# A change to a kernel

A Trainium2 kernel in raw Bass for eight cores. Each change is traced through the code before it is run; then its result is given, and at the end why.

## The inputs

From the reference program:

~~~python
kernel_name = 'mk_recurrent_d1_jaxref_2048_9d3a5e'
def setup_inputs(seed: int = 0):
    np.random.seed(seed)
    _w = jnp.asarray
    def _L0_attn_setup():
        import jax, jax.numpy as jnp
        import numpy as np
        D_HEAD = 64
        WINDOW = 64
        ROPE_BASE = 10000.0
        def _rope(x):
            L, d = (x.shape[-2], x.shape[-1])
            half = d // 2
            inv_freq = 1.0 / ROPE_BASE ** (jnp.arange(half, dtype=jnp.float32) / half)
            ang = jnp.arange(L, dtype=jnp.float32)[:, None] * inv_freq
            cos, sin = (jnp.cos(ang), jnp.sin(ang))
            x1, x2 = (x[..., :half], x[..., half:])
            return jnp.concatenate([x1 * cos - x2 * sin, x1 * sin + x2 * cos], axis=-1)
        key = jax.random.key(seed)
        ks = jax.random.split(key, 4)
        B, L, D, H = (4, 2048, 2048, 2048)
        nh = H // D_HEAD
        S = 16
        u = jax.random.normal(ks[0], (B, L, D), jnp.float32)
        Wqkv = jax.random.normal(ks[1], (3 * H, D), jnp.float32) / np.sqrt(D)
        bqkv = jnp.zeros((3 * H,), jnp.float32)
        Wo = jax.random.normal(ks[2], (D, H), jnp.float32) / np.sqrt(H)
        bo = jnp.zeros((D,), jnp.float32)
        sinks = jax.random.normal(ks[3], (nh, S, D_HEAD), jnp.float32) / np.sqrt(D_HEAD)
        return {'u': u, 'Wqkv': Wqkv, 'bqkv': bqkv, 'Wo': Wo, 'bo': bo, 'sinks': sinks}
    _L0_attn_in = _L0_attn_setup()
    def _L0_ffn_setup():
        import jax, jax.numpy as jnp
        import numpy as np
        HIDDEN = 2048
        INTER = 8192
        BATCH, LOCAL_SEQ = (2, 4096)
        key = jax.random.key(seed)
        k1, k2, k3 = jax.random.split(key, 3)
        h_shard = jax.random.normal(k1, (BATCH, LOCAL_SEQ, HIDDEN), dtype=jnp.float32)
        w_gate_up = jax.random.normal(k2, (2 * INTER, HIDDEN), dtype=jnp.float32) * 0.02
        w_down = jax.random.normal(k3, (HIDDEN, INTER), dtype=jnp.float32) * 0.02
        return {'h_shard': h_shard, 'w_gate_up': w_gate_up, 'w_down': w_down}
    _L0_ffn_in = _L0_ffn_setup()
    _d = {
        "L0_attn_u": _L0_attn_in["u"],
        "L0_attn_Wqkv": _L0_attn_in["Wqkv"],
        "L0_attn_bqkv": _L0_attn_in["bqkv"],
        "L0_attn_Wo": _L0_attn_in["Wo"],
        "L0_attn_bo": _L0_attn_in["bo"],
        "L0_attn_sinks": _L0_attn_in["sinks"],
        "L0_ffn_w_gate_up": _L0_ffn_in["w_gate_up"],
        "L0_ffn_w_down": _L0_ffn_in["w_down"],
    }
    _x0 = _d["L0_attn_u"]
    _d["L0_attn_u"] = jax.random.normal(jax.random.fold_in(jax.random.key(seed), 1), (2, 4096, 2048), dtype=_x0.dtype)
    del _x0
    return _d
~~~

## The kernel

This version passes the check below. Parts that the changes do not touch are left out, as marked.

~~~python
import numpy as np
from contextlib import ExitStack
import concourse.bass as bass
import concourse.mybir as mybir
from concourse.bass_utils import run_bass_kernel_spmd
F32 = mybir.dt.float32
BF16 = mybir.dt.bfloat16
AF = mybir.ActivationFunctionType
OP = mybir.AluOpType
B, L, D = 2, 4096, 2048
NCORE = 8
TOK = 1024
HALO = 64
EXT = TOK + 2 * HALO
NT = EXT // 128
DH = 64
NH = 32
NS = 16
NEG = 1.0e30
NQUAD = 8
UQ = 15
WIN = 208
LAG = 6
TURN = 4
NU = 128
NRING = 6
NGRP = 64
NBLK = 8
LAST_TICK = NU + LAG
M1, M3, M4, M7, M5, M2, M6 = range(7)
W_FFN = NQUAD * 6
W_OUT = W_FFN + NBLK * 24
W_ALL = W_OUT + 16
def w_group(i):
    return W_FFN + 24 * (i // 8) + 2 * (i % 8)
def w_down(b, op):
    return W_FFN + 24 * b + 16 + op
def build_program2():
    nc = bass.Bass("TRN2", target_bir_lowering=False)
    d_u = nc.dram_tensor("u_ext", [EXT, D], F32, kind="ExternalInput").ap()
    d_xt = nc.dram_tensor("x_feat", [D, TOK], F32, kind="ExternalInput").ap()
    d_wqkv = nc.dram_tensor("wqkv_pack", [48, 128, 2048], F32, kind="ExternalInput").ap()
    d_wo = nc.dram_tensor("wo_pack", [16, 128, 2048], F32, kind="ExternalInput").ap()
    d_wgu = nc.dram_tensor("wgu_pack", [128, 128, 2048], F32, kind="ExternalInput").ap()
    d_wd = nc.dram_tensor("wd_pack", [64, 128, 2048], F32, kind="ExternalInput").ap()
    d_bias = nc.dram_tensor("bias_pc", [128, 64], F32, kind="ExternalInput").ap()
    d_bv = nc.dram_tensor("bias_v", [1, 2048], F32, kind="ExternalInput").ap()
    d_sinkt = nc.dram_tensor("sinks_t", [128, 16 * NS], F32, kind="ExternalInput").ap()
    d_sinkn = nc.dram_tensor("sinks_n", [NS, 2048], F32, kind="ExternalInput").ap()
    d_ck = nc.dram_tensor("ck", [128, EXT], F32, kind="ExternalInput").ap()
    d_sk = nc.dram_tensor("sk", [128, EXT], F32, kind="ExternalInput").ap()
    d_masks = nc.dram_tensor("masks", [128, 4 * 128], F32, kind="ExternalInput").ap()
    d_ident = nc.dram_tensor("ident", [128, 128], F32, kind="ExternalInput").ap()
    d_consts = nc.dram_tensor("consts", [128, 4], F32, kind="ExternalInput").ap()
    d_out = nc.dram_tensor("out", [D, TOK], F32, kind="ExternalOutput").ap()
    d_oscr = nc.dram_tensor("o_scr", [16, 128, TOK], BF16, kind="Internal").ap()
    with ExitStack() as glob:
        eg = glob.enter_context
        def sem(name):
            return eg(nc.semaphore(name))
        base = 16512
        def at(name, off, shape, dt):
            return nc.alloc_sbuf_tensor_at(name, shape, dt, offset=base + off)
        O_XN, O_RING, O_CONST, O_S, O_T = 0, 36864, 61440, 69120, 93696
        O_SNAP, O_G, O_H, O_GSB, O_X = 103936, 110080, 118272, 134656, 200192
# ... lines 66 to 109 left out
        p_bf = [at(f"p_bf{i}", o_att + 52352 + 1024 * i, [128, 512], BF16) for i in range(6)]
        p_t = [at(f"p_t{i}", o_att + 58496 + 1024 * i, [128, 4, 128], BF16) for i in range(6)]
        o_buf = [at(f"o_buf{i}", O_X + 4096 + 2048 * i, [128, TOK], BF16) for i in range(2)]
        u_at = [O_S, O_S + 8192, o_att + 44160, o_att + 52352]
# ... lines 114 to 118 left out
        bank = [eg(nc.psum_tensor(f"bank{i}", [128, 512], F32)) for i in range(6)]
        sT = ExitStack()
        tbank = [sT.enter_context(nc.psum_tensor(f"tbank{i}", [128, 8, 128], BF16)) for i in range(2)]
        sT.close()
        bank += [eg(nc.psum_tensor(f"bank{i + 6}", [128, 512], F32)) for i in range(2)]
# ... lines 124 to 153 left out
        s_nm = sem("p_normed")
        s_tn = sem("p_turned")
        s_pt = sem("p_t_evicted")
        s_pv = sem("pv_done")
        s_oev = sem("o_evicted")
        s_ost = [sem(f"o_stored{i}") for i in range(2)]
        s_xs = sem("xsums_done")
# ... lines 161 to 196 left out
        NV = 5
        def span(w, part):
            return (HALO + 512 * part, 512) if w in (QA, QB) else (384 * part, 384)
        beside = [[] for _ in range(UQ * NQUAD)]
        step = 0
        for g, many in zip(range(1, NQUAD), (12, 17, 17, 17, 17, 16, 16)):
            first = 5 if g == 1 else 0
            for k in range(first, UQ):
                upto = many * (k + 1 - first) // (UQ - first)
                while step < sum((12, 17, 17, 17, 17, 16, 16)[:g - 1]) + upto:
                    beside[UQ * g + k].append(step)
                    step += 1
        assert step == NU - 16
        def ticks_at(q):
            k = NU - 16 + (q - 4) // 2
            return [k] if q >= 4 and q % 2 == 0 and k < LAST_TICK else []
        def early(i):
            return i < 6
# ... lines 215 to 223 left out
        def down_order(op):
            return ((M3, M6, M5, M4, M1, M7, M2) if op == 0 else
                    (M1, M3, M4, M6, M5, M2, M7) if op == 7 else (M3, M4, M6, M1, M5, M2, M7))
        def dws_order(op):
            return (M3, M4, M1, M7, M6) if op == 0 else (M1, M3, M4, M6, M7) if op == 7 else (M3, M4, M6, M1, M7)
        def ws_order(i):
            return (M1, M3, M4, M6, M7) if i >= 8 and i % 8 == 0 else (M1, M3, M4, M7, M6)
        def snap_order(op):
            return (M3, M6, M4) if op == 0 else (M3, M4, M6)
        def dsn_n(n, r):
            return 3 * n + snap_order(n % 8).index(r) + 1
        def acc_order(op):
            return ("12", "22", "11", "21") if op == 0 else ("22", "12", "21", "11")
        def acc_n(n, r):
            return 4 * n + acc_order(n % 8).index({M1: "22", M3: "12", M4: "21", M6: "11"}[r]) + 1
        def dp_n(b, op, r):
            return 7 * (8 * b + op) + down_order(op).index(r) + 1
        DONE = 7 * 8
        HS5, HS1, HS2, HA21, HA12 = range(5)
        def hs_n(j, x):
            return 5 * j + ((HA21, HS5, HS1, HS2, HA12) if j % 4 == 3 else (HS5, HS1, HS2, HA21, HA12)).index(x) + 1
        def g_part(op, x):
            return g_sb[:, 2 * op + (x in ("12", "22")), (512 if x in ("21", "22") else 0):][:, 0:512]
        def act_n(j, x):
            return 4 * j + {"12": 1, "11": 2, "21": 3, "22": 4}[x]
        def pool_h(j):
            return 2 * (j + 1) + 2 * min(j + 1, 3) - (j + 1) // 4
        def pool_h11(j):
            return pool_h(j) - (0 if j % 4 == 3 else 1)
        def pool_g(j, x):
            return pool_h(j - 1) + (1 if x == "11" else 2)
        def down_snaps(op):
            return (gate[2], gate[0], gate[1]) if op % 2 else (snap4, snap3, snap1)
        def load_u(s, i):
            if i >= 4:
                s.wait_ge(s_xn, i - 3)
            s.dma_start(out=u_buf[i % 4][:], in_=d_u[i * 128:(i + 1) * 128, :]).then_inc(s_u[i % 4], 16)
        def stage_q(s, g, h):
            if h == 0:
                s.wait_ge(s_comb, 5 * g + (4 if g == 0 else 2))
                if g >= 2:
                    s.wait_ge(s_sc, 16 * (g - 1))
                if g <= 1:
                    s.wait_ge(s_zst, 3)
            for half in range(2):
                lo = 64 * h + half * 32
                s.dma_start(out=q_bd[g % 2][lo:lo + 32, :, :, 64 * h:64 * h + 64],
                            in_=st_q[half][64 * h:64 * h + 64, :].rearrange("p (n q) -> p n q", n=16)
                            ).then_inc(s_qst[g % 2], 16)
        def stage_k(s, g, h):
            if h == 0:
                s.wait_ge(s_comb, 5 * g + 5)
                if g >= 2:
                    s.wait_ge(s_sc, 16 * (g - 1))
            for half in range(2):
                lo = 64 * h + half * 32
                s.dma_start(out=k_f[g % 2][lo:lo + 32, :, :, 0:128],
                            in_=st_k[half][64 * h:64 * h + 64, :].rearrange("p (t c) -> p t c", t=NT)
                            ).then_inc(s_kst[g % 2], 16)
        def load_vb(s, g):
            if g >= 2:
                s.wait_ge(s_vev, NV * (g - 1))
            s.dma_start(out=vb[g % 2][:], in_=d_bv[:, 256 * g:256 * g + 256].to_broadcast([128, 256])
                        ).then_inc(s_vb[g % 2], 16)
        def copy_sinks(s, g):
            if g >= 2:
                s.wait_ge(s_pv, 16 * (g - 1))
            if g <= 1:
                s.wait_ge(s_zero, 1)
                s.wait_ge(s_msk, 48)
            s.dma_start(out=e_lo[g % 2][0:NS, :, :],
                        in_=sinkn[:, g * 256:(g + 1) * 256].unsqueeze(1).to_broadcast([NS, 8, 256])
                        ).then_inc(s_e[g % 2], 16)
            s.dma_start(out=e_hi[g % 2][112:128, :, :],
                        in_=sinkn[:, g * 256:(g + 1) * 256].unsqueeze(1).to_broadcast([NS, 8, 256])
                        ).then_inc(s_e[g % 2], 16)
        def copy_e(s, g):
            s.wait_ge(s_vev, NV * (g + 1))
            s.dma_start(out=e_lo[g % 2][16:80, :, :], in_=v_t[g % 2][0:64, 1:9, :]).then_inc(s_e[g % 2], 16)
            s.dma_start(out=e_hi[g % 2][48:112, :, :], in_=v_t[g % 2][64:128, 0:8, :]).then_inc(s_e[g % 2], 16)
        def store_o(s, c):
            s.wait_ge(s_oev, 8 * (c + 1))
            s.dma_start(out=d_oscr[c], in_=o_buf[c % 2][:]).then_inc(s_ost[c % 2], 16)
        def tick_sync(s, k):
            if k >= LAG + 9 and (k - LAG - 9) % 8 == 0:
                store_o(s, (k - LAG - 9) // 8)
        def run_sync(s):
# ... lines 311 to 344 left out
            for q in range(7 * NBLK):
                for k in ticks_at(q):
                    tick_sync(s, k)
                    if k == NU - 15:
                        copy_e(s, NQUAD - 1)
            store_o(s, 15)
# ... lines 351 to 391 left out
        def rope_sum(p, g, m, is_q, part):
            lo, ln = (512 * part, 512) if is_q else (384 * part, 384)
            st = st_q if is_q else st_k
            r = rot[4 * (m % 2):4 * (m % 2) + 4]
            p.wait_ge(s_rope, 2 * (m + 1))
            if g >= 1:
                p.wait_ge((s_qst if is_q else s_kst)[(g - 1) % 2], 64 * ((g - 1) // 2 + 1))
            p.tensor_tensor(st[0][:, lo:lo + ln], r[0][:, 0:ln], r[2][:, 0:ln], OP.subtract)
            p.tensor_tensor(st[1][:, lo:lo + ln], r[1][:, 0:ln], r[3][:, 0:ln], OP.add).then_inc(s_comb, 1)
        def lay_sinks(p, g):
            if g == 0:
                p.wait_ge(s_msk, 48)
            if g >= 2:
                p.wait_ge(s_sc, 16 * (g - 1))
            p.tensor_copy(k_f[g % 2][:, :, :, 128:144],
                          sinkt[:, 2 * g:2 * g + 2, :].unsqueeze(2).to_broadcast([128, 2, NT, NS])
                          ).then_inc(s_ks, 1)
        def norm_p(p, k):
            if 0 <= k - 1 < NU:
                u = k - 1
                p.wait_ge(s_rc, u + 1)
                p.tensor_tensor(p_bf[u % 6][:, 0:WIN], p_bf[u % 6][:, 0:WIN],
                                rinv[u % 3][:, 0:1].to_broadcast([128, WIN]), OP.mult)
                p.tensor_tensor(p_bf[u % 6][:, 304:512], p_bf[u % 6][:, 304:512],
                                rinv[u % 3][:, 1:2].to_broadcast([128, WIN]), OP.mult).then_inc(s_nm, 1)
# ... lines 417 to 443 left out
        def down_pool(p, b, op):
            n = 8 * b + op
            sn6, sn3, sn4 = down_snaps(op)
            second, third = ((sn6, OP.subtract), (sn4, OP.add)) if op == 0 else ((sn4, OP.add), (sn6, OP.subtract))
            p.wait_ge(s_dsn, 3 * n + 2)
            p.tensor_tensor(sn3[:], sn3[:], second[0][:], second[1]).then_inc(s_de, 1)
            p.wait_ge(s_dsn, 3 * n + 3)
            p.wait_ge(s_de, 3 * n + 1)
            p.tensor_tensor(sn3[:], sn3[:], third[0][:], third[1]).then_inc(s_de, 1)
            p.wait_ge(s_acc, acc_n(n, M1))
            p.wait_ge(s_de, 3 * n + 2)
            p.tensor_tensor(g_part(op, "22"), g_part(op, "22"), sn3[:], OP.add).then_inc(s_de, 1)
        def down_finish(p, op):
            n = 8 * (NBLK - 1) + op
            p.wait_ge(s_acc, 4 * n + 4)
            p.wait_ge(s_de, 3 * n + 3)
            p.tensor_tensor(g_part(op, "11"), g_part(op, "11"), g_part(op, "22"), OP.add).then_inc(s_gs, 1)
            p.wait_ge(s_gs, 3 * op + 1)
            p.tensor_tensor(g_part(op, "11"), g_part(op, "11"), g_part(op, "12"), OP.subtract).then_inc(s_gs, 1)
            p.wait_ge(s_gs, 3 * op + 2)
            p.tensor_tensor(g_part(op, "22"), g_part(op, "22"), g_part(op, "21"), OP.subtract).then_inc(s_gs, 1)
# ... lines 465 to 534 left out
        def turn_x(t, i):
            t.wait_ge(s_xn, i + 1)
            for hf in range(2):
                if i >= 1:
                    t.wait_ge(s_xt, 2 * (i - 1) + hf + 1)
                for kc in range(8):
                    c = (8 * hf + kc) * 128
                    ins = t.transpose(tbank[hf][:, kc, :], xn_bf[i % 2][:, c:c + 128], ident[:])
                ins.then_inc(s_tr, 1)
        def proj(t, n):
# ... lines 545 to 583 left out
        def values(t, u):
            g, pp, x = u // 16, (u // 8) % 2, u % 8
            cols = slice(pp * 128, (pp + 1) * 128)
            t.wait_ge(s_pt, u + 1)
            if u >= 2:
                t.wait_ge(s_oev, u - 1)
            if x == 0:
                t.wait_ge(s_vev, NV * (g + 1))
                t.wait_ge(s_e[g % 2], 64 * (g // 2 + 1))
            pt, o = p_t[u % 6], bank[6 + u % 2]
            t.matmul(o[:, 0:128], v_t[g % 2][:, x, cols], pt[:, 0, :], start=True, stop=False)
            t.matmul(o[:, 0:128], e_lo[g % 2][0:80, x, cols], pt[0:80, 1, :], start=False, stop=True)
            t.matmul(o[:, 128:256], v_t[g % 2][:, x + 1, cols], pt[:, 3, :], start=True, stop=False)
            t.matmul(o[:, 128:256], e_hi[g % 2][:, x, cols], pt[:, 2, :], start=False,
                     stop=True).then_inc(s_pv, 1)
        def turn_p(t, u):
            t.wait_ge(s_nm, u + 1)
            if u >= 2:
                t.wait_ge(s_pt, u - 1)
            else:
                t.wait_ge(s_xt, 2 * NT)
            for x in range(4):
                ins = t.transpose(tbank[u % 2][:, 4 + x, :], p_bf[u % 6][:, 128 * x:128 * x + 128], ident[:])
            ins.then_inc(s_tn, 1)
        def tick_tensor(t, k):
            if k < NU:
                scores(t, k)
            if 0 <= k - TURN < NU:
                turn_p(t, k - TURN)
            if 0 <= k - LAG:
                values(t, k - LAG)
# ... lines 615 to 633 left out
            elif r in (M3, M4):
                if i % 2 == 1 and early(i - 1):
                    t.wait_ge(s_dv, names[i - 1, "g12" if r == M3 else "g21"])
                elif i % 2 == 1:
                    t.wait_ge(s_act, act_n(i // 2, "12" if r == M3 else "21"))
                else:
                    t.wait_ge(s_dv, names[i - 1, "h12" if r == M3 else "h21"])
            elif r == M6:
                t.wait_ge(s_dv, names[i - 1, "c22"])
            if r in (M7, M5, M2):
                t.wait_ge(s_snap, 3 * i + {M7: 1, M5: 2, M2: 3}[r])
            for kc in range(8):
                ins = t.matmul(bank[bk][:], wt[:, kc * 128:(kc + 1) * 128], x[:, kc, :],
                               start=(first and kc == 0), stop=(kc == 7), skip_group_check=True)
            ins.then_inc(s_p, 1)
        def down(t, b, op):
            n, w, j = 8 * b + op, w_down(b, op), 4 * b + 3
            t.wait_ge(s_w[w % NRING], 16 * (w // NRING + 1))
            wt = ring[w % NRING]
            half = slice(512 * (op % 2), 512 * (op % 2) + 512)
            odd, even = hid[:, 1:8:2, :], hid[:, 0:8:2, :]
            set4 = 4 * (1 - op % 2)
            for r in down_order(op):
                bk, ws, x = {M1: (0, wsum[0][:, half], hs1[:]), M3: (1, wsum[1][:, half], even[:, :, 0:512]),
                             M4: (2, wsum[2][:, half], odd[:, :, 512:1024]),
                             M7: (3, wsum[3][:, half], odd[:, :, 0:512]),
                             M5: (1, wt[:, 1536:2048], hs5[:]), M2: (2, wt[:, 0:512], hs2[:]),
                             M6: (3, wsum[4][:, half], even[:, :, 512:1024])}[r]
                first = r in (M1, M3, M4, M6)
                if r in (M1, M3, M4, M7, M6):
                    t.wait_ge(s_dws, 5 * n + dws_order(op).index(r) + 1)
                if first and op >= 2:
                    t.wait_ge(s_acc, acc_n(n - 2, r))
                elif first and op == 1:
                    t.wait_ge(s_dv, names[2 * j + 1, {M1: "c11", M3: "h12", M4: "h21", M6: "c22"}[r]])
                elif first and n == 0:
                    t.wait_ge(s_ex, NU)
                    t.wait_ge(s_oev, NU)
                elif first:
                    t.wait_ge(s_acc, acc_n(n - 2, r))
                if r in (M5, M2, M7):
                    t.wait_ge(s_dsn, dsn_n(n, {M5: M3, M2: M4, M7: M6}[r]))
                if op == 0 and r not in (M3, M4):
                    t.wait_ge(s_hs, 5 * j)
                elif op == 0:
                    t.wait_ge(s_hp, pool_h(j - 1))
                for kc in range(4):
                    if op == 0 and kc == 3:
                        if r == M3:
                            t.wait_ge(s_hp, pool_h11(j))
                        elif r == M4:
                            t.wait_ge(s_dv, names[2 * j + 1, "h22"])
                        else:
                            t.wait_ge(s_hs, hs_n(j, {M5: HS5, M1: HS1, M2: HS2, M7: HA12, M6: HA21}[r]))
                    xk = ha21[:] if r == M6 and kc == 3 else x[:, kc, :]
                    ins = t.matmul(bank[set4 + bk][:], ws[:, kc * 128:(kc + 1) * 128], xk,
                                   start=(first and kc == 0), stop=(kc == 3), skip_group_check=True)
                ins.then_inc(s_dp, 1)
        def outproj(t, oc):
            w = W_OUT + oc
            t.wait_ge(s_w[w % NRING], 16 * (w // NRING + 1))
            t.wait_ge(s_osb, 16)
            for hf in range(2):
                n = 2 * oc + hf
                if n >= 4:
                    t.wait_ge(s_r, n - 3)
                else:
                    t.wait_ge(s_acc, 4 * 8 * NBLK)
                for kc in range(16):
                    ins = t.matmul(bank[n % 4][:], ring[w % NRING][:, kc * 128:(kc + 1) * 128],
                                   o_sb[:, kc, hf * 512:(hf + 1) * 512], start=(kc == 0), stop=(kc == 15))
                ins.then_inc(s_op, 1)
        def run_tensor(t):
            t.wait_ge(s_id, 16)
            turn_x(t, 0)
            turn_x(t, 1)
            turn_x(t, 2)
            proj(t, 0)
            proj(t, 1)
            turn_x(t, 3)
            turn_x(t, 4)
            proj(t, 2)
            proj(t, 3)
            turn_x(t, 5)
            proj(t, 4)
            proj(t, 5)
            turn_x(t, 6)
            proj(t, 6)
            turn_x(t, 7)
            proj(t, 7)
            proj(t, 8)
            turn_x(t, 8)
            for n in range(9, UQ):
                proj(t, n)
            for n in range(UQ, UQ * NQUAD):
                proj(t, n)
                for k in beside[n]:
                    tick_tensor(t, k)
            for b in range(NBLK):
                for i in range(8 * b, 8 * b + 8):
                    for r in range(7):
                        product(t, i, r)
                        for k in ticks_at(7 * i + r):
                            tick_tensor(t, k)
                for op in range(8):
                    down(t, b, op)
            for oc in range(16):
                outproj(t, oc)
        def norm_stats(v, i):
            v.wait_ge(s_u[i % 4], 16 * (i // 4 + 1))
            for x in range(4):
                v.bn_stats(stats[:, i % 2, 6 * x:6 * x + 6], u_buf[i % 4][:, 512 * x:512 * (x + 1)])
            v.drain()
            v.bn_aggr(mv[:, i, :], stats[:, i % 2, :]).then_inc(s_mv, 1)
        def norm_apply(v, i):
            v.wait_ge(s_std, i + 1)
            v.reciprocal(rstd[:, i:i + 1], std[:, i:i + 1])
            v.drain()
            if i >= 2:
                v.wait_ge(s_tr, 2 * (i - 1))
            v.tensor_scalar(xn_bf[i % 2][:], u_buf[i % 4][:], mv[:, i, 0:1], rstd[:, i:i + 1],
                            OP.subtract, OP.mult).then_inc(s_xn, 1)
        def rotate(v, n):
            g, w, part = unit[n]
            lo, ln = span(w, part)
            second = w in (QB, KB)
            m = (qk_upto[n] - 1) // 2
            r = rot[4 * (m % 2) + (2 if second else 0):]
            if w in (QA, QB):
                ct, st = cq_t[:, 512 * part:512 * part + 512], sq_t[:, 512 * part:512 * part + 512]
                b = bias[:, 4 * g + w:4 * g + w + 1]
            else:
                ct, st = ck_t[:, lo:lo + ln], sk_t[:, lo:lo + ln]
                b = bias[:, 4 * g + w:4 * g + w + 1]
            if second:
                ct, st = st, ct
            v.wait_ge(s_mm, n + 1)
            if m >= 2:
                v.wait_ge(s_comb, m - 1)
            v.scalar_tensor_tensor(r[0][:, 0:ln], bank[n % 4][:, 0:ln], b, ct, OP.add, OP.mult)
            v.scalar_tensor_tensor(r[1][:, 0:ln], bank[n % 4][:, 0:ln], b, st, OP.add,
                                   OP.mult).then_inc(s_rope, 1)
        def evict_v(v, n):
            g, w, part = unit[n]
            nt = min(2, NT - 2 * part)
            v.wait_ge(s_mm, n + 1)
            v.wait_ge(s_vb[g % 2], 16 * (g // 2 + 1))
            if g >= 2:
                v.wait_ge(s_pv, 16 * (g - 1))
            v.tensor_tensor(v_t[g % 2][:, 2 * part:2 * part + nt, :],
                            bank[n % 4][:, 0:256 * nt].rearrange("p (t c) -> p t c", t=nt),
                            vb[g % 2][:].unsqueeze(1).to_broadcast([128, nt, 256]), OP.add).then_inc(s_vev, 1)
        def tick_vector(v, k):
            if k < NU:
                x = k % 8
                v.wait_ge(s_sc, k + 1)
                mk = slice(0, 2) if x == 0 else slice(2, 4) if x == 7 else slice(1, 3)
                sb = bank[4 + k % 2]
                edge = bass.AP(tensor=sb[:].tensor, offset=0, ap=[[512, 128], [WIN, 2], [144, 2], [1, 64]])
                v.tensor_tensor(edge, edge, masks[:, mk, :, :], OP.add).then_inc(s_mk, 1)
                v.wait_ge(s_mk, k + 1)
                if k >= 3:
                    v.wait_ge(s_ex, k - 2)
                v.tensor_reduce(nmax[k % 3][:], sb[:, 0:2 * WIN].rearrange("p (e c) -> p e c", e=2),
                                mybir.AxisListType.X, OP.min).then_inc(s_mx, 1)
        def recip_vector(v, k):
            if 0 <= k - 1 < NU:
                u = k - 1
                v.wait_ge(s_ex, u + 1)
                if u >= 3:
                    v.wait_ge(s_nm, u - 2)
                v.reciprocal(rinv[u % 3][:], rsum[u % 3][:]).then_inc(s_rc, 1)
        def weight_sum(v, i, x):
            n1, n2 = ring[w_group(i) % NRING], ring[(w_group(i) + 1) % NRING]
            b11, b21, b12, b22 = n1[:, 0:1024], n1[:, 1024:2048], n2[:, 0:1024], n2[:, 1024:2048]
            in0, in1, op = [(b11, b22, OP.add), (b12, b22, OP.subtract), (b21, b11, OP.subtract),
                            (b21, b22, OP.add), (b11, b12, OP.add)][x]
            for w in (w_group(i), w_group(i) + 1):
                v.wait_ge(s_w[w % NRING], 16 * (w // NRING + 1))
            if i >= 1 and i % 8 == 0:
                v.wait_ge(s_dp, dp_n(i // 8 - 1, 7, (M1, M3, M4, M7, M6)[x]))
            elif i >= 1:
                v.wait_ge(s_p, 7 * (i - 1) + (M1, M3, M4, M7, M6)[x] + 1)
            else:
                v.wait_ge(s_comb, 5 * NQUAD)
            v.tensor_tensor(wsum[x][:], in0, in1, op).then_inc(s_ws, 1)
        def down_wsum(v, b, op, r):
            wt = ring[w_down(b, op) % NRING]
            b11, b21, b12, b22 = [wt[:, 512 * k:512 * k + 512] for k in range(4)]
            x, in0, in1, f = {M1: (0, b11, b22, OP.add), M3: (1, b12, b22, OP.subtract),
                              M4: (2, b21, b11, OP.subtract), M7: (3, b21, b22, OP.add),
                              M6: (4, b11, b12, OP.add)}[r]
            v.wait_ge(s_w[w_down(b, op) % NRING], 16 * (w_down(b, op) // NRING + 1))
            if op >= 2:
                v.wait_ge(s_dp, dp_n(b, op - 2, r))
            else:
                v.wait_ge(s_p, 7 * (8 * b + 7) + r + 1)
            half = slice(512 * (op % 2), 512 * (op % 2) + 512)
            v.tensor_tensor(wsum[x][:, half], in0, in1, f).then_inc(s_dws, 1)
        def next_wsum(v, b, op, r):
            if op + 1 < 8:
                down_wsum(v, b, op + 1, r)
            elif b + 1 < NBLK:
                weight_sum(v, 8 * b + 8, (M1, M3, M4, M7, M6).index(r))
        def hid_parts(j):
            c = j % 4
            return (hid[:, 2 * c, 0:512], hid[:, 2 * c + 1, 0:512],
                    hid[:, 2 * c, 512:1024], hid[:, 2 * c + 1, 512:1024])
        def hid_sums(v, j):
            c = j % 4
            h11, h12, h21, h22 = hid_parts(j)
            if c == 0 and j >= 4:
                v.wait_ge(s_dp, DONE * (j // 4))
            if j == 0:
                v.wait_ge(s_e[0], 64 * 4)
                v.wait_ge(s_e[1], 64 * 4)
                v.wait_ge(s_kst[1], 64 * 4)
                v.wait_ge(s_tr, 2 * NT)
            v.wait_ge(s_dv, names[2 * j + 1, "c22"])
            v.wait_ge(s_hp, pool_h11(j))
            v.tensor_tensor(hs5[:, c, :], h11, h12, OP.add).then_inc(s_hs, 1)
            v.wait_ge(s_hp, pool_h(j))
            v.tensor_tensor(hs1[:, c, :], h11, h22, OP.add).then_inc(s_hs, 1)
            v.tensor_tensor(hs2[:, c, :], h21, h22, OP.add).then_inc(s_hs, 1)
            v.wait_ge(s_hs, hs_n(j, HS2))
            v.tensor_tensor(h21, h11, h21, OP.subtract).then_inc(s_hs, 1)
            v.wait_ge(s_hs, hs_n(j, HS5))
            v.tensor_tensor(h12, h12, h22, OP.subtract).then_inc(s_hs, 1)
        def last_sums_a(v, j):
            h11, h12, h21, h22 = hid_parts(j)
            if j == 3:
                v.wait_ge(s_ex, NU)
            v.wait_ge(s_hp, pool_h11(j))
            v.wait_ge(s_dv, names[2 * j + 1, "h21"])
            v.tensor_tensor(ha21[:], h11, h21, OP.subtract).then_inc(s_hs, 1)
            v.tensor_tensor(hs5[:, 3, :], h11, h12, OP.add).then_inc(s_hs, 1)
        def last_sums_b(v, j):
            h11, h12, h21, h22 = hid_parts(j)
            v.wait_ge(s_dv, names[2 * j + 1, "c22"])
            v.wait_ge(s_act, act_n(j, "22"))
            v.tensor_tensor(h22, snap1[:], gate[3][:], OP.mult).then_inc(s_dv, 1)
            v.wait_ge(s_dv, names[2 * j + 1, "h22"])
            v.tensor_tensor(hs1[:, 3, :], h11, h22, OP.add).then_inc(s_hs, 1)
            v.tensor_tensor(hs2[:, 3, :], h21, h22, OP.add).then_inc(s_hs, 1)
            v.wait_ge(s_hs, hs_n(j, HS5))
            v.tensor_tensor(h12, h12, h22, OP.subtract).then_inc(s_hs, 1)
        def down_add(v, b, op, x):
            n = 8 * b + op
            bk, r = {"22": (0, M1), "12": (1, M5), "21": (2, M2), "11": (3, M7)}[x]
            g, pb = g_part(op, x), bank[4 * (1 - op % 2) + bk]
            v.wait_ge(s_dp, dp_n(b, op, r))
            if n == 0:
                v.wait_ge(s_pv, NU)
                v.wait_ge(s_oev, NU)
            if b == 0:
                v.tensor_copy(g, pb[:]).then_inc(s_acc, 1)
            else:
                v.wait_ge(s_acc, 4 * (n - 7))
                if x == "22":
                    v.wait_ge(s_de, 3 * (n - 7))
                v.tensor_tensor(g, g, pb[:], OP.add).then_inc(s_acc, 1)
        def down_vector(v, b, op):
            if op == 0:
                steps = (M3, M4, "12", M6, "22", M1, "11", M7, "21")
            elif op == 6:
                steps = (M1, M3, "22", M4, "12", M6, "21", "11", M7)
            elif op == 7:
                steps = (M1, M3, M4, "22", "12", "21", "11", M6, M7)
            else:
                steps = (M3, M4, "22", M6, "12", M1, "21", "11", M7)
            for x in steps:
                if x in (M1, M3, M4, M6, M7):
                    next_wsum(v, b, op, x)
                else:
                    down_add(v, b, op, x)
        def group_vector(v, i, r):
            j, up = i // 2, i % 2 == 1
            a, bb, c, d = bank[0], bank[1], bank[2], bank[3]
            half = 2 * (j % 4)
            if r in (M1, M3, M4, M7) and (i + 1) % 8:
                weight_sum(v, i + 1, (M1, M3, M4, M7).index(r))
            if r in (M3, M4, M7) and (i + 1) % 8 == 0:
                for x in {M3: (M3,), M4: (M4, M1), M7: (M7,)}[r]:
                    down_wsum(v, i // 8, 0, x)
            if r == M4 and not up and i % 8:
                hid_sums(v, j - 1)
            if r in (M5, M2):
                sn, bk, lo, ch, x1, x2 = (snap3, bb, 0, 1, "12", "11") if r == M5 else \
                                         (snap1, c, 512, 0, "21", "22")
                if up and j % 4 == 0:
                    v.wait_ge(s_dp, DONE * (j // 4))
                v.wait_ge(s_sn, 2 * i + 2)
                v.wait_ge(s_p, 7 * i + r + 1)
                v.tensor_tensor(sn[:], sn[:], bk[:], OP.subtract).then_inc(s_dv, 1)
                if up:
                    gt = gate[1 if x1 == "12" else 2]
                    if early(i):
                        v.wait_ge(s_dv, names[i - 1, "g" + x1])
                    else:
                        v.wait_ge(s_act, act_n(j, x1))
                    v.tensor_tensor(hid[:, half + ch, lo:lo + 512], bk[:], gt[:], OP.mult).then_inc(s_dv, 1)
            if r == M6 and i % 8 == 7:
                down_wsum(v, i // 8, 0, M6)
                last_sums_a(v, j)
            if r in (M5, M6):
                sn, bk, x = (snap3, a, "11") if r == M5 else (snap1, d, "22")
                v.wait_ge(s_dv, names[i, "t" if r == M5 else "u"])
                if r == M6:
                    v.wait_ge(s_p, 7 * i + M6 + 1)
                v.tensor_tensor(sn[:], bk[:], sn[:], OP.add).then_inc(s_dv, 1)
                if not up and early(i):
                    x1, gt, bk2 = ("12", gate[1], bb) if r == M5 else ("21", gate[2], c)
                    v.wait_ge(s_act, act_n(j, x1))
                    v.tensor_tensor(gt[:], gt[:], bk2[:], OP.mult).then_inc(s_dv, 1)
                if r == M6 and (i + 1) % 8:
                    weight_sum(v, i + 1, 4)
                if r == M6 and i % 8 == 7:
                    last_sums_b(v, j)
        def run_vector(v):
            a11, a22 = xn[:, 0:8, HALO:HALO + 512], xn[:, 8:16, HALO + 512:HALO + 1024]
            a12, a21 = xn[:, 8:16, HALO:HALO + 512], xn[:, 0:8, HALO + 512:HALO + 1024]
            for i in range(5):
                norm_stats(v, i)
                norm_apply(v, i)
            v.wait_ge(s_tab, 32)
            v.tensor_scalar(cq_t[:], ck_t[:, HALO:HALO + TOK], -0.125, None, OP.mult)
            v.tensor_scalar(sq_t[:], sk_t[:, HALO:HALO + TOK], -0.125, None, OP.mult).then_inc(s_cq, 1)
            v.wait_ge(s_cst, 16)
            rotate(v, 0)
            rotate(v, 1)
            norm_stats(v, 5)
            norm_apply(v, 5)
            v.wait_ge(s_cq, 1)
            rotate(v, 2)
            rotate(v, 3)
            norm_stats(v, 6)
            norm_apply(v, 6)
            rotate(v, 4)
            rotate(v, 5)
            norm_stats(v, 7)
            norm_apply(v, 7)
            evict_v(v, 6)
            norm_stats(v, 8)
            norm_apply(v, 8)
            evict_v(v, 7)
            evict_v(v, 8)
            for n in range(9, 13):
                rotate(v, n)
            evict_v(v, 13)
            evict_v(v, 14)
            v.wait_ge(s_msk, 48)
            for n in range(UQ, UQ * NQUAD):
                g, k = n // UQ, n % UQ
                for x in beside[n]:
                    recip_vector(v, x)
                    tick_vector(v, x)
                if is_v[n]:
                    evict_v(v, n)
                else:
                    rotate(v, n)
                if g == NQUAD - 1 and k == 10:
                    v.tensor_tensor(xs1[:], a11, a22, OP.add).then_inc(s_xs, 1)
                if g == NQUAD - 1 and k == 11:
                    v.tensor_tensor(xs2[:], a21, a22, OP.add).then_inc(s_xs, 1)
                if g == NQUAD - 1 and k == 12:
                    v.tensor_tensor(xs5[:], a11, a12, OP.add).then_inc(s_xs, 1)
                if g == NQUAD - 1 and k >= 13:
                    for x in range(3 * (k - 13), min(5, 3 * (k - 13) + 3)):
                        weight_sum(v, 0, x)
            v.wait_ge(s_mm, UQ * NQUAD)
            v.wait_ge(s_xs, 3)
            v.tensor_tensor(a12, a12, a22, OP.subtract).then_inc(s_xs, 1)
            v.tensor_tensor(a21, a21, a11, OP.subtract).then_inc(s_xs, 1)
            for b in range(NBLK):
                for i in range(8 * b, 8 * b + 8):
                    for r in range(7):
                        for k in ticks_at(7 * i + r):
                            recip_vector(v, k)
                        group_vector(v, i, r)
                        for k in ticks_at(7 * i + r):
                            tick_vector(v, k)
                for op in range(8):
                    down_vector(v, b, op)
            for oc in range(16):
                for hf in range(2):
                    n = 2 * oc + hf
                    cols = slice(hf * 512, (hf + 1) * 512)
                    v.wait_ge(s_op, n + 1)
                    v.wait_ge(s_sg, oc + 1)
                    if oc >= 3:
                        v.wait_ge(s_out[oc % 3], 32 * (oc // 3))
                    v.scalar_tensor_tensor(r_buf[oc % 3][:, cols], bank[n % 4][:], bias[:, 48 + oc:49 + oc],
                                           g_sb[:, oc, cols], OP.add, OP.mult).then_inc(s_r, 1)
                    v.wait_ge(s_x[oc % 3], 16 * (oc // 3 + 1))
                    v.wait_ge(s_r, n + 1)
                    v.tensor_tensor(r_buf[oc % 3][:, cols], r_buf[oc % 3][:, cols], x_buf[oc % 3][:, cols],
                                    OP.add).then_inc(s_add, 1)
        def root(sc, i):
            sc.wait_ge(s_mv, i + 1)
            sc.activation(std[:, i:i + 1], mv[:, i, 1:2], AF.Sqrt, bias=consts[:, 0:1]).then_inc(s_std, 1)
        def evict_x(sc, i):
            for hf in range(2):
                sc.wait_ge(s_tr, 2 * i + hf + 1)
                sc.activation(xn[:, 8 * hf:8 * hf + 8, i * 128:(i + 1) * 128], tbank[hf][:],
                              AF.Copy).then_inc(s_xt, 1)
        def evict_p(sc, u):
            sc.wait_ge(s_tn, u + 1)
            if u >= 6:
                sc.wait_ge(s_pv, u - 5)
            sc.activation(p_t[u % 6][:], tbank[u % 2][:, 4:8, :], AF.Copy).then_inc(s_pt, 1)
        def tick_scalar(sc, k):
            if 0 <= k - TURN - 1 < NU:
                evict_p(sc, k - TURN - 1)
            if 0 <= k - LAG:
                u = k - LAG
                c, x = u // 8, u % 8
                sc.wait_ge(s_pv, u + 1)
                if c >= 2 and x == 0:
                    sc.wait_ge(s_ost[c % 2], 16 * (c // 2))
                src = bank[6 + u % 2][:, 0:256].rearrange("p (e h q) -> p e h q", e=2, h=2)
                for h in range(2):
                    dst = o_buf[c % 2][64 * h:64 * h + 64, 128 * x:128 * x + 128]
                    ins = sc.activation(dst.rearrange("p (e q) -> p e q", e=2),
                                        src[64 * h:64 * h + 64, :, h, :], AF.Copy)
                ins.then_inc(s_oev, 1)
            if k < NU:
                sb = bank[4 + k % 2]
                sc.wait_ge(s_mx, k + 1)
                if k >= 6:
                    sc.wait_ge(s_tn, k - 5)
                else:
                    sc.wait_ge(s_zero, 1)
                if k >= 3:
                    sc.wait_ge(s_rc, k - 2)
                sc.activation(p_bf[k % 6][:, 0:WIN], sb[:, 0:WIN], AF.Exp, bias=nmax[k % 3][:, 0:1],
                              scale=-1.0, accum_out=rsum[k % 3][:, 0:1])
                sc.activation(p_bf[k % 6][:, 304:512], sb[:, WIN:2 * WIN], AF.Exp, bias=nmax[k % 3][:, 1:2],
                              scale=-1.0, accum_out=rsum[k % 3][:, 1:2]).then_inc(s_ex, 1)
        def group_scalar(sc, i, r):
            j, up = i // 2, i % 2 == 1
            if r in (M1, M3, M4):
                sn = {M1: snap1, M3: snap3, M4: snap4}[r]
                x = {M1: "22", M3: "11"}.get(r)
                sc.wait_ge(s_p, 7 * i + r + 1)
                if i == 0:
                    sc.wait_ge(s_comb, 5 * NQUAD)
                elif i % 8 == 0:
                    sc.wait_ge(s_de, 3 * (i - 1))
                elif r == M4:
                    sc.wait_ge(s_sn, 2 * i - 1)
                elif not up:
                    sc.wait_ge(s_hp, pool_h(j - 1) if r == M1 else pool_h11(j - 1))
                elif early(i):
                    sc.wait_ge(s_hp, pool_g(j, x))
                else:
                    sc.wait_ge(s_act, act_n(j, x))
                sc.activation(sn[:], bank[{M1: 0, M3: 1, M4: 2}[r]][:], AF.Copy).then_inc(s_snap, 1)
            if not up and r in (M5, M2):
                x, gt, bk = ("12", gate[1], bank[1]) if r == M5 else ("21", gate[2], bank[2])
                sc.wait_ge(s_dv, names[i, "t" if r == M5 else "u"])
                if j >= 1:
                    sc.wait_ge(s_dv, names[i - 1, "h12" if r == M5 else "h21"])
                if i % 8 == 0 and j >= 1:
                    sc.wait_ge(s_de, 3 * i)
                if j == 0:
                    sc.wait_ge(s_qst[1], 64 * 4)
                    sc.wait_ge(s_kst[1], 64 * 4)
                gated(sc, i, x, gt, bk)
            if not up and r in (M5, M6):
                x, gt, sn = ("11", gate[0], snap3) if r == M5 else ("22", gate[3], snap1)
                sc.wait_ge(s_dv, names[i, "c" + x])
                if j >= 1:
                    sc.wait_ge(s_hp, pool_h11(j - 1) if x == "11" else pool_h(j - 1))
                if i % 8 == 0 and j >= 1 and x == "22":
                    sc.wait_ge(s_dv, names[i - 1, "h22"])
                gated(sc, i, x, gt, sn)
        def down_scalar(sc, b, op):
            n, j = 8 * b + op, 4 * b + 3
            sn6, sn3, sn4 = down_snaps(op)
            for r in snap_order(op):
                sn, bk = {M3: (sn3, 1), M4: (sn4, 2), M6: (sn6, 3)}[r]
                sc.wait_ge(s_dp, dp_n(b, op, r))
                if op >= 2:
                    sc.wait_ge(s_de, 3 * (n - 1))
                elif r == M3:
                    sc.wait_ge(s_hp, pool_h11(j))
                elif r == M4:
                    sc.wait_ge(s_dv, names[2 * j + 1, "h22"])
                else:
                    sc.wait_ge(s_dv, names[2 * j + 1, "h21"])
                    sc.wait_ge(s_sn, 2 * (2 * j + 1) + 1)
                sc.activation(sn[:], bank[4 * (1 - op % 2) + bk][:], AF.Copy).then_inc(s_dsn, 1)
        def gated(sc, i, x, gt, src):
            if early(i):
                n = act_n(i // 2, x)
                sc.activation(gt[:], src[:], AF.Tanh, scale=0.5).then_inc(s_th, 1)
                sc.wait_ge(s_th, n)
                sc.activation(gt[:], gt[:], AF.Identity, scale=0.5, bias=consts[:, 1:2]).then_inc(s_act, 1)
            else:
                sc.activation(gt[:], src[:], AF.Silu).then_inc(s_act, 1)
        def run_scalar(sc):
            sc.wait_ge(s_eps, 16)
            sc.activation(warm[:], consts[:, 0:1], AF.Sqrt)
            for i in range(NT):
                root(sc, i)
                evict_x(sc, i)
            for n in range(UQ, UQ * NQUAD):
                for k in beside[n]:
                    tick_scalar(sc, k)
            for b in range(NBLK):
                for i in range(8 * b, 8 * b + 8):
                    for r in range(7):
                        group_scalar(sc, i, r)
                        for k in ticks_at(7 * i + r):
                            tick_scalar(sc, k)
                for op in range(8):
                    down_scalar(sc, b, op)
            for oc in range(16):
                sc.wait_ge(s_gs, 3 * (oc // 2 + 1))
                sc.activation(g_sb[:, oc, :], g_sb[:, oc, :], AF.Silu).then_inc(s_sg, 1)
        block.sync(run_sync)
        block.gpsimd(run_gpsimd)
        block.tensor(run_tensor)
        block.vector(run_vector)
        block.scalar(run_scalar)
        return nc
def _pack(w):
    n = w.shape[0] // 128
    return np.ascontiguousarray(w.reshape(n, 128, 16, 128).transpose(0, 3, 2, 1)).reshape(n, 128, 2048)
def _prep_inputs(L0_attn_u, L0_attn_Wqkv, L0_attn_bqkv, L0_attn_Wo, L0_attn_bo,
                 L0_attn_sinks, L0_ffn_w_gate_up, L0_ffn_w_down):
    u = np.ascontiguousarray(L0_attn_u, dtype=np.float32)
    Wqkv = np.asarray(L0_attn_Wqkv, dtype=np.float32)
    bqkv = np.asarray(L0_attn_bqkv, dtype=np.float32)
    Wo = np.asarray(L0_attn_Wo, dtype=np.float32)
    bo = np.asarray(L0_attn_bo, dtype=np.float32)
    sinks = np.asarray(L0_attn_sinks, dtype=np.float32)
    Wgu = np.asarray(L0_ffn_w_gate_up, dtype=np.float32)
    Wd = np.asarray(L0_ffn_w_down, dtype=np.float32)
    rows = []
    for g in range(8):
        a = np.array([64 * (4 * g + 2 * a + h) + p for h in range(2) for p in range(32) for a in range(2)])
        rows += [a, a + 32, 2048 + a, 2048 + a + 32,
                 4096 + 256 * g + np.arange(128), 4096 + 256 * g + 128 + np.arange(128)]
    rows = np.stack(rows)
    wqkv_pack = _pack(Wqkv[rows.reshape(-1)])
    wo_pack = _pack(Wo)
    order = []
    for j in range(32):
        order += [2 * j, 2 * j + 1, 64 + 2 * j, 64 + 2 * j + 1]
    wgu_pack = np.ascontiguousarray(_pack(Wgu)[order])
    wd_pack = np.ascontiguousarray(
        Wd.reshape(8, 2, 128, 8, 4, 2, 128).transpose(3, 0, 6, 1, 5, 4, 2)).reshape(64, 128, 2048)
    bias_pc = np.zeros((128, 64), np.float32)
    for g in range(8):
        for w in range(4):
            bias_pc[:, 4 * g + w] = bqkv[rows[6 * g + w]]
    bias_pc[:, 48:64] = bo.reshape(16, 128).T
    sinks_t = np.ascontiguousarray(sinks.reshape(16, 2, NS, DH).transpose(1, 3, 0, 2)).reshape(128, 16 * NS)
    sinks_n = np.ascontiguousarray(sinks.transpose(1, 0, 2)).reshape(NS, 2048)
    ident = np.eye(128, dtype=np.float32)
    consts = np.broadcast_to(np.array([1e-5, 0.5, 0.0, 0.0], np.float32), (128, 4)).copy()
    _lg = np.float32(np.log(10000.0))
    _ex = (np.arange(32, dtype=np.float32) / np.float32(32)).astype(np.float32)
    inv32 = (np.float32(1.0) / np.exp((_ex * _lg).astype(np.float32)
             .astype(np.float64)).astype(np.float32)).astype(np.float32)
    def rope_tables(pos):
        ang = (inv32[:, None] * pos.astype(np.float32)).astype(np.float32)
        c = np.cos(ang.astype(np.float64)).astype(np.float32)
        sn = np.sin(ang.astype(np.float64)).astype(np.float32)
        return tuple(np.ascontiguousarray(np.tile(np.repeat(x, 2, axis=0), (2, 1))) for x in (c, sn))
    ii = (np.arange(128) % 64)[:, None]
    jj = np.arange(192)[None, :]
    band = np.where((jj >= ii) & (jj <= ii + 128), 0.0, NEG).astype(np.float32)
    def edges(m):
        return np.concatenate([m[:, 0:64], m[:, 128:192]], axis=1)
    in_maps = []
    for c in range(NCORE):
# ... lines 1212 to 1230 left out
def kernel(L0_attn_u, L0_attn_Wqkv, L0_attn_bqkv, L0_attn_Wo, L0_attn_bo,
           L0_attn_sinks, L0_ffn_w_gate_up, L0_ffn_w_down):
    in_maps = _prep_inputs(L0_attn_u, L0_attn_Wqkv, L0_attn_bqkv, L0_attn_Wo,
                           L0_attn_bo, L0_attn_sinks, L0_ffn_w_gate_up,
                           L0_ffn_w_down)
    nc = build_program2()
    res = run_bass_kernel_spmd(nc, in_maps, core_ids=list(range(NCORE)))
    out = np.empty((B, L, D), np.float32)
    for c in range(NCORE):
        b, q4 = c // 4, c % 4
        out[b, q4 * TOK:(q4 + 1) * TOK] = res.results[c]["out"].T
    return out
~~~

## The check

Each version is built for the chip and then run in the instruction-level simulator with its race detector on. The run must end, and the outputs must be finite and agree with the reference within bounds. A version can fail by a data race, a semaphore race, a deadlock, NaN or inf, wrong values, a read of memory that it has not written, or a refusal by the build. The simulator fills memory that was never written with NaN and refuses most reads of bytes that still belong to an earlier tile.

## Change 1, to the kernel above

~~~diff
--- before.py
+++ after.py
@@ -796,6 +796,13 @@
                     v.wait_ge(s_ex, k - 2)
                 v.tensor_reduce(nmax[k % 3][:], sb[:, 0:2 * WIN].rearrange("p (e c) -> p e c", e=2),
                                 mybir.AxisListType.X, OP.min).then_inc(s_mx, 1)
+        def evict_p(v, u):
+            v.wait_ge(s_tn, u + 1)
+            if u >= 2:
+                v.wait_ge(s_oev, u - 1)
+            if u >= 6:
+                v.wait_ge(s_pv, u - 5)
+            v.tensor_copy(p_t[u % 6][:], tbank[u % 2][:, 4:8, :]).then_inc(s_pt, 1)
         def recip_vector(v, k):
             if 0 <= k - 1 < NU:
                 u = k - 1
@@ -986,6 +993,8 @@
                 g, k = n // UQ, n % UQ
                 for x in beside[n]:
                     recip_vector(v, x)
+                    if 0 <= x - TURN - 1 < NU:
+                        evict_p(v, x - TURN - 1)
                     tick_vector(v, x)
                 if is_v[n]:
                     evict_v(v, n)
@@ -1011,6 +1020,8 @@
                             recip_vector(v, k)
                         group_vector(v, i, r)
                         for k in ticks_at(7 * i + r):
+                            if 0 <= k - TURN - 1 < NU:
+                                evict_p(v, k - TURN - 1)
                             tick_vector(v, k)
                 for op in range(8):
                     down_vector(v, b, op)
@@ -1036,14 +1047,7 @@
                 sc.wait_ge(s_tr, 2 * i + hf + 1)
                 sc.activation(xn[:, 8 * hf:8 * hf + 8, i * 128:(i + 1) * 128], tbank[hf][:],
                               AF.Copy).then_inc(s_xt, 1)
-        def evict_p(sc, u):
-            sc.wait_ge(s_tn, u + 1)
-            if u >= 6:
-                sc.wait_ge(s_pv, u - 5)
-            sc.activation(p_t[u % 6][:], tbank[u % 2][:, 4:8, :], AF.Copy).then_inc(s_pt, 1)
         def tick_scalar(sc, k):
-            if 0 <= k - TURN - 1 < NU:
-                evict_p(sc, k - TURN - 1)
             if 0 <= k - LAG:
                 u = k - LAG
                 c, x = u // 8, u % 8
~~~

### Trace

1. The diff, hunk by hunk.
 - Hunk 1: a new `evict_p(v, u)` on the vector queue. It waits on `s_tn`, `s_oev` (new) and `s_pv`, reads `tbank[u % 2][:, 4:8, :]`, writes `p_t[u % 6]` and increments `s_pt`.
 - Hunk 2: in the projection phase, vector order per tick x becomes recip(x), evict_p(x-5), tick_vector(x).
 - Hunk 3: in the FFN phase it becomes recip(k), group_vector, evict_p(k-5), tick_vector(k).
 - Hunk 4: the scalar version and its call at the head of `tick_scalar` go, with its waits on `s_tn` and `s_pv`.

2. Operand legality. `v.tensor_copy(p_t[u % 6][:], tbank[u % 2][:, 4:8, :])` reads bf16 from PSUM and writes bf16 to SBUF, both [128,4,128]. The Trainium skill's page "PSUM — Partial Sum Buffer" lets VectorE read any dtype at a multiple of its element size; the 4-byte rule binds writes into PSUM only. The offset is 4*128*2 = 1024 bytes, so it is aligned. All 512 columns come from the four transposes of `turn_p`. A copy is exact in bf16, so values do not change.

3. Which PSUM bank is this? `tbank` is [128,8,128] bf16 = 2048 bytes, one bank. `sT.close()` frees the two, then `bank6` and `bank7` are allocated, so `tbank[i]` lies on `bank[6 + i]`. `values` uses columns 0:256 fp32 = bytes 0..1023; the P transposes use bytes 1024..2047. The same page says that two engines on one bank × quadrant collide even at disjoint columns, reads against reads included. Formerly the scalar engine did both reads; now vector and scalar share the banks.

4. Can vector `evict_p(u)` overlap the scalar output eviction in the same bank? The units of that parity are u-2 and u.
 - u = 10: `v.wait_ge(s_oev, u - 1)` asks 9, so outputs 0..8 are evicted, unit 8 included. The output of unit 10 needs `sc.wait_ge(s_pv, 11)`; values(10) needs `t.wait_ge(s_pt, 11)`, which is this very copy.
 - u = 127: the wait is 126, covering unit 125; unit 127 lies behind `s_pt` 128.
 - u = 0, 1 have no earlier output in their bank. Earlier scalar reads by `evict_x` precede `turn_p` through `s_xt` 2*NT.
 The copy sits strictly between the two scalar reads.

5. Can the tensor engine write the bank during the copy? turn_p(u) is before it by `s_tn` u+1. turn_p(u+2) waits `s_pt` u+1. values(u-2) finished before output u-2 was read, which the `s_oev` wait covers. values(u) waits `s_pt` u+1. All four are fenced.

6. Did the old scalar order also protect turn_p(u) against output eviction u-4? turn_p(u) waits `s_pt` u-1, which is evict_p(u-2). Formerly that followed output u-4 on the scalar queue. Now evict_p(u-2) itself waits `s_oev` (u-2)-1 = u-3, i.e. outputs 0..u-4. For u = 4: evict_p(2) waits 1, output 0. Output u-2 comes after values(u-2), which follows turn_p(u) in the tensor queue and whose completion feeds `s_pv`; the Trainium skill's TensorE page states that matmuls complete in program order. The lost order is restored by the added wait.

7. SBUF side of `p_t`. Slot u % 6 was last read by values(u-6); `v.wait_ge(s_pv, u - 5)` covers it (u = 6 asks 1). The reader values(u) waits `s_pt` u+1. `p_t` may share bytes with `u_at[3]` = o_att+52352..60543; turn_p(0) waits `s_xt` 18, behind all transposes and hence all `s_xn`. Later users of these bytes must follow the tensor reads, hence the copies; `down_add` for n == 0 waits `s_pv` and `s_oev` at NU.

8. Semaphores. `s_pt` is incremented by one engine only, in unit order; `s_oev` by scalar, `s_tn` by tensor. No `s_dv` increment is added, so the `names` counts hold. The removed scalar waits: exp keeps its own `s_tn` k-5 for k >= 6, and output eviction keeps `s_pv`. No scalar line relied on the removed ones.

9. Deadlock in the projection phase. Vector tick x: evict_p(x-5) asks `s_tn` x-4, from tensor tick x-1. tick_vector(x) right after asks `s_sc` x+1, from scores(x), which tensor issues after all of tick x-1; so this is no new demand while x < NU. It asks `s_oev` x-6, output x-7, made in scalar tick x-1 before exp(x-1); recip(x) has already waited `s_ex` x. Tensor tick x asks `s_pt` x-5, from vector tick x-1. At x = 20: evict_p(15) needs tensor tick 19, whose turn_p(15) and values(13) need `s_pt` 14, from vector tick 18. The lag is positive.

10. Does vector work between ticks now block something? Formerly `s_pt` u+1 needed vector through tick u+4 (exp(u+4) before scalar's eviction); now it needs vector at tick u+5. The sharp case is `evict_v`, which waits `s_pv` 16*(g-1).
 - g = 2: values(15) sits in tensor tick 21; evict_p(15) is in vector tick 20, the old need was tick 19. The section starts at step 12 with 17*(k+1)//15: k=6 gives 7 steps (to 18), k=7 gives 9 (19 and 20). Both fall in k=7, before that unit's eviction.
 - g = 3: starts at 29; evict_p(31) at tick 36, in k=7. g = 4: starts at 46, tick 52 is the 7th, k=6. g = 5: start 63, tick 68, 6th, k=5. g = 6 and 7: starts 80 and 96, ticks 84 and 100, each the 5th, k=4.
 The table `unit` is left out, but the working g = 2 already forces V units at k >= 7 (the old tick 19 is in k=7), and every new need lies at k <= 7 ahead of the unit's eviction. If the order is alike in all groups from 1 on, nothing closes a cycle.
 - `rotate` waits `s_comb` and `s_mm` n+1; proj(n) precedes tensor's ticks of n.

11. Deadlock in the FFN phase. Tick k is at q = 4 + 2(k-112). Tensor at q needs vector's evict at q-2, which follows group_vector(q-2); that waits at most products up to q-2, already issued. k = 118 (q=16): hid_sums(0) precedes the evict and waits `s_e`, `s_hp`, `s_kst`; tensor passes tick 118 on vector tick 117 alone.
 Past NU: k = 129..132 have no `s_ex`/`s_sc` cover. k = 132 (q=44) asks `s_tn` 128 from tensor tick 131 and `s_oev` 126 from scalar tick 131 (q=42), after group_scalar M1 of i=6, which waits `s_hp` pool_h(2); vector's own hid_sums(2) at q=44 already waited pool_h(2). Last copy is u=127, values(127) is at k=133 (q=46). `group_pool` and `run_gpsimd` are left out; no printed pool line waits on `s_pt`.

12. Weighing. The riskiest new access is the vector read of a bank that scalar also reads; `v.wait_ge(s_oev, u - 1)` closes it on one side, and the chain `s_pt` → `s_pv` on the other. The remaining doubt is the hidden unit order and the pool interleave in the wait graph. The forecast is a pass.

Verdict before the run: it passes the check (chance of passing: 88 in 100).

### Result

The version passed the check. It also gave the right result on a Trainium2 chip.

## Why change 1 passed

A near version failed with a data race:

~~~text
PsumBankConflict: PSUM bank conflict (core 0): DVE READ(tbank0) and the earlier Activation READ(bank6) both use PSUM bank 6, partitions 0-31, and nothing orders them: the earlier instruction is Activation instruction #570 and engine DVE is only synchronized with Activation instructions through #568.
Prior Instruction I-22921 : ACT Activation out=[dt.bfloat16@o_buf1_127_set+256:[[1024, 64], [1, 128]]] in=[dt.float32@bank6_set:[[512, 64], [128, 2], [1, 64]], 0, 1, 0] func=ActivationFunctionType.Copy 
Current Instruction I-17495 : DVE TensorCopy out=[dt.bfloat16@p_t4_124_set:[[512, 128], [1, 512]]] in=[dt.bfloat16@tbank0_set+512:[[1024, 128], [1, 512]]]  update:S[p_t_evicted]++1
~~~

From that version to this one:

~~~diff
--- before.py
+++ after.py
@@ -799,4 +799,6 @@
         def evict_p(v, u):
             v.wait_ge(s_tn, u + 1)
+            if u >= 2:
+                v.wait_ge(s_oev, u - 1)
             if u >= 6:
                 v.wait_ge(s_pv, u - 5)
~~~

The copy out of `tbank[u % 2]` moved from the scalar queue to the vector queue, while the output eviction out of `bank[6 + u % 2]` stayed on scalar. Both are the same physical bank at disjoint columns, and the Trainium skill's PSUM page counts two engines reading one bank × quadrant as a collision. Before the change, both reads sat on one scalar queue and could not meet.

Now copy u must be fenced from output evictions u-2 and u. Output u follows through `s_pt`, then values(u), then `sc.wait_ge(s_pv, u + 1)`. Output u-2 is fenced by `v.wait_ge(s_oev, u - 1)`: `s_oev` at u-1 means outputs 0 to u-2 are done. Up to u = 123 the `s_ex` wait of `recip_vector` in the same tick u+5 already covers it, since exp(u+4) follows output u-2 on the scalar queue. For u = 124 to 127, ticks 129 to 132, `recip_vector` does nothing and the new wait is the only fence.

The near version lacks exactly that wait. Its message names a DVE TensorCopy from `tbank0` into `p_t4` against an earlier Activation read of `bank6` into `o_buf1` at element offset 256, both on PSUM bank 6, with DVE synchronized only through Activation #568 and the read being #570. The offsets count elements, as `tbank0_set+512` for byte 1024 shows, so 256 is column 256 and x = 2. With slot 4, `o_buf1` and an even unit, copy u and output u-2 can be 28 and 26, 76 and 74, or 124 and 122. The unit is not printed, but only 124 and 122 lie past the cover of `s_ex`.

The trace in hindsight. The forecast was right, and steps 3 to 5 decided it: shared bank, disjoint columns, and the added `s_oev` wait between the two scalar reads of that parity.

Recounted: u = 10 asks 9, covering outputs 0 to 8; u = 127 asks 126, covering unit 125; k = 132 asks `s_tn` 128 and `s_oev` 126. These hold.

Steps 9 to 11 rested partly on left-out lines: the `unit` table ("If the order is alike in all groups") and the pool interleave. The completed run settles both doubts about deadlock for this build. Step 7's overlap of `p_t` with `u_at[3]` is likewise settled for the simulator by the clean run.

To carry over. When a PSUM read moves to another engine, list every other access to the same physical bank, aliased names and disjoint columns included, and find the wait that replaces the lost queue order on each side.
